# A change to a kernel

A Trainium2 kernel in raw Bass. Each change is traced through the code before it is run; then its result is given, and at the end why.

## The inputs

From the reference program:

~~~python
kernel_name = 'mk_metaformer_d1_conv_nhwc256_r2_9c6d52'
~~~

The reference program's inputs, by name, type and shape:

~~~text
x: float32 [1, 256, 64, 128]
L0_conv_protein_pair: float32 [1, 256, 256, 64]
L0_conv_compound_pair: float32 [1, 64, 64, 64]
L0_conv_z_mask: float32 [1, 256, 64, 1]
L0_conv_ln_w: float32 [128]
L0_conv_ln_b: float32 [128]
L0_conv_lnc_w: float32 [64]
L0_conv_lnc_b: float32 [64]
L0_conv_gate_w: float32 [128, 64]
L0_conv_gate_b: float32 [64]
L0_conv_lin_w: float32 [128, 64]
L0_conv_lin_b: float32 [64]
L0_conv_eg_w: float32 [128, 128]
L0_conv_eg_b: float32 [128]
L0_conv_as_w: float32 [64, 128]
L0_conv_as_b: float32 [128]
L0_ffn_Wr: float32 [128, 8]
L0_ffn_br: float32 [8]
L0_ffn_ln_g: float32 [8, 128]
L0_ffn_ln_b: float32 [8, 128]
L0_ffn_W1: float32 [8, 128, 512]
L0_ffn_b1: float32 [8, 512]
L0_ffn_W2: float32 [8, 512, 128]
L0_ffn_b2: float32 [8, 128]
~~~

## The kernel

This version passes the check below. Parts that the changes do not touch are left out, as marked.

~~~python
import numpy as np
import concourse.bass as bass
from concourse import mybir
from contextlib import ExitStack
f32 = mybir.dt.float32
bf16 = mybir.dt.bfloat16
ALU = mybir.AluOpType
ACT = mybir.ActivationFunctionType
AX = mybir.AxisListType
P = 128
NP, NC, E, C = 256, 64, 128, 64
IC = NP // P
TG = 4
GROUPS = IC * NC // TG
GH = GROUPS // IC
XB = 4
# ... lines 17 to 33 stand in the diff
BATCHES = ((0, 0, NC), (1, 0, SPLIT), (1, SPLIT, NC))
AHEAD = 7
BIG = 3.0e38
f16 = mybir.dt.float16
i32 = mybir.dt.int32
u32 = mybir.dt.uint32
def pipeline(eng, count, unroll, stages, depth=2, before=None, after=None):
    longest = max(max(lag) if isinstance(lag, tuple) else lag for lag, _ in stages)
    peel = -(-(longest + depth) // unroll)
    def step(n, u, top):
        for lag, stage in stages:
            if isinstance(lag, tuple):
                at_work = [not isinstance(n, int) or 0 <= n - l < top for l in lag]
                if any(at_work):
                    stage(n, u, at_work)
                continue
            if isinstance(n, int) and not 0 <= n - lag < top:
                continue
            stage(n - lag, (u - lag) % unroll)
    for n in range(peel * unroll):
        if before and n % unroll == 0:
            before(n)
        step(n, n % unroll, count)
    if after:
        assert after[0] >= count - 1
    with eng.Fori(peel, count // unroll) as t:
        if before:
            before(t * unroll)
        for u in range(unroll):
            step(t * unroll + u, u, count)
    if after and after[0] == count - 1:
        after[1]()
    for n in range(count, count + longest):
        if before and n % unroll == 0:
            before(n)
        step(n, n % unroll, count)
        if after and after[0] == n:
            after[1]()
def wait_reuse(eng, sem, n, depth, base=0):
    if isinstance(n, int) and n < depth:
        if base:
# ... lines 75 to 82 stand in the diff
        def sem(name):
            return ctx.enter_context(nc.semaphore(name))
        PPb = sb("PPb", [P, P, IC * C])
        AB = sb("AB", [P, IC, C, NC])
# ... lines 87 to 90 left out
        rows = sb("rows", [P, NC, ROW])
        xr = rows[:, :, :].rearrange("p j r -> p (j r)")[:, 0:XS * TG * E].rearrange("p (s t e) -> p s t e", s=XS, t=TG)
        work = sb("work", [P, 5632])
# ... lines 94 to 120 left out
        ident = Wr_ident[:, NE:]
# ... lines 122 to 131 left out
        xk = ABTf[:, 0:2048].rearrange("p (s t e) -> p s t e", s=4, t=TG)
# ... lines 133 to 168 stand in the diff
        W1s = flat[:, 8192:12288].rearrange("p (e h) -> p e h", e=NE)
        W2s = flat[:, 12288:16384].rearrange("p (e k d) -> p e k d", e=NE, k=HC)
        b1r = CPz[0:1, :, :].rearrange("p c j -> p (c j)")
        ABf = AB[:, :, :, :].rearrange("p h c j -> p (h c j)")
# ... lines 173 to 196 stand in the diff
            "w_loaded u_loaded v_setup p_setup t_setup cp_loaded cp_done "
# ... lines 198 to 200 left out
            "x1T_psum x1T_copied x1_kept logit_psum logit_done "
# ... lines 202 to 208 stand in the diff
        g_loaded = [sem(f"g_loaded{u}") for u in range(4)]
        pp_loaded = [sem(f"pp_loaded{u}") for u in range(IC)]
# ... lines 211 to 219 stand in the diff
        block = ctx.enter_context(nc.Block())
        x3 = x.rearrange("o (p h) j e -> (o h) p j e", p=P)
        g4 = g_dram.rearrange("p (n q) -> p n q", n=GROUPS)
        NW, NV = 8, 9
        out_rows = out.rearrange("o i j e -> (o i j) e")
        @block.sync
        def _(sp):
# ... lines 227 to 231 left out
            def load_x(n, u):
                wait_reuse(sp, s.x_normP, n, XS)
                wait_reuse(sp, s.x_normA, n, XS)
                sp.dma_start(xr[:, u, :, :].rearrange("p t e -> p (t e)"),
                             xg[bass.ds(n // GH, 1), :, bass.ds(n % GH, 1), :].rearrange("h p n q -> p (h n q)")).then_inc(x_loaded[u], 16)
# ... lines 237 to 239 left out
                if u % 4 == 0:
                    for q in range(2):
                        sp.dma_start(CPraw[q * C:(q + 1) * C, bass.ds(n * 2, 8), :],
# ... lines 243 to 249 stand in the diff
                        sp.wait_ge(g_stored[v], 16 * (GROUPS // 4))
                else:
                    sp.wait_ge(s.tail_done, 1)
                sp.wait_ge(s.blk_done, 8 * (h + 1))
                def load_gates(n, u):
                    wait_reuse(sp, s.x1_kept, n, 4, GH * h)
                    wait_reuse(sp, s.x1T_psum, n, 4, GH * h)
                    sp.dma_start(gr[:, u, :, :].rearrange("p t e -> p (t e)"),
                                 g4[:, bass.ds(n + GH * h, 1), :].rearrange("p a q -> p (a q)")).then_inc(g_loaded[u], 16)
                    sp.dma_start(xk[:, u, :, :].rearrange("p t e -> p (t e)"),
                                 xg[h:h + 1, :, bass.ds(n, 1), :].rearrange("h p n q -> p (h n q)")).then_inc(g_loaded[u], 16)
# ... lines 261 to 264 left out
            sp.dma_start(W1s, W1.rearrange("e d h -> d e h")).then_inc(fw_loaded, 16)
            sp.dma_start(W2s, W2.rearrange("e (k p) d -> p e k d", p=P)).then_inc(fw_loaded, 16)
            sp.dma_start(b1r, b1.rearrange("(o e) d -> o (e d)", o=1)).then_inc(fw_loaded, 16)
# ... lines 268 to 282 stand in the diff
            sp.wait_ge(s.tbl_done, 1)
# ... lines 284 to 304 stand in the diff
            pool.memset(allone[:, :], 1.0).then_inc(s.p_setup, 1)
            pool.memset(meanw[:, :], 1.0 / P).then_inc(s.p_setup, 1)
            pool.memset(run[:, :], 0.0).then_inc(s.p_setup, 1)
            pool.wait_ge(s.p_setup, 10)
            pool.affine_select(out=ident[:, :], in_=ident[:, :], compare_op=ALU.not_equal, fill=1.0,
                               base=0, pattern=[[-1, P]], channel_multiplier=1).then_inc(s.p_setup, 1)
            pool.tensor_copy(K8[:, :], K8i).then_inc(s.p_setup, 1)
            pool.tensor_copy(IG[:, :], IGi[:, :]).then_inc(s.p_setup, 1)
            pool.tensor_copy(tau[:, :], taui[:, :]).then_inc(s.p_setup, 1)
            pool.affine_select(out=tri[:, :], in_=tri[:, :], compare_op=ALU.is_ge, fill=0.0,
                               base=-1, pattern=[[1, P]], channel_multiplier=-1).then_inc(s.p_setup, 1)
# ... lines 316 to 336 left out
            for h in range(IC):
# ... lines 338 to 355 left out
                def scatter(j0, j1):
                    for j in range(j0, j1):
                        pool.indirect_dma_start(row_dram, bass.IndirectOffsetOnAxis(ap=idx[:, j:j + 1], axis=0),
                                                rows[:, j, :], None).then_inc(scattered, 16)
                if h == 0:
                    pipeline(pool, GH, 2, [((0, X1LAG), power)])
                    pool.wait_ge(s.tail, 12)
                    set_keep(0)
                else:
                    for g in range(AHEAD):
                        move_rows(g)
# ... lines 367 to 372 stand in the diff
                            move_rows(AHEAD + i // 2)
                        if i == GH:
                            pool.wait_ge(s.tail_done, 2)
                        if i >= GH:
# ... lines 377 to 410 stand in the diff
            row = lambda a: a.rearrange("(o n) -> o n", o=1)
            with nc.allow_non_contiguous_dma(reason="vectors of weights"):
# ... lines 413 to 430 left out
            def norm_x(n, u):
# ... lines 432 to 435 left out
                for t in (2, 3):
                    c = u % XB * TG + t
                    i = act.activation(zh[:, u % 2, t, :], xr[:, u, t, :], ACT.Identity, bias=xsh[:, v, c:c + 1],
                                       scale=xrs[:, v, c:c + 1])
# ... lines 440 to 465 left out
            for h in range(IC):
# ... lines 467 to 501 left out
                def weights(b):
                    _, j0, j1 = BATCHES[b]
# ... lines 504 to 511 left out
                if h:
# ... lines 513 to 518 left out
                    act.activation(gbT, ps[7][:, 0:2 * NE], ACT.Copy).then_inc(s.gb_kept, 1)
                    act.wait_ge(s.gb_kept, 1)
                    for e in range(NE):
                        a = act.activation(Am[:, e, :], ident[:, :], ACT.Identity, bias=gbT[:, NE + e:NE + e + 1], scale=gbT[:, e:e + 1])
                    a.then_inc(s.am_done, 1)
                weights(2 * h)
# ... lines 525 to 547 stand in the diff
            def stat_x(b):
# ... lines 549 to 618 left out
            for n in range(GROUPS + 2):
# ... lines 620 to 624 left out
                    dve.memset(CPz[:, :, :], 0.0).then_inc(s.v_setup, 1)
# ... lines 626 to 632 stand in the diff
            def choose(b):
                h, j0, j1 = BATCHES[b]
                nj, c = j1 - j0, choices[b]
                tails = [TAIL * b]
                def tail(i):
                    i.then_inc(s.tail, 1)
                    tails[0] += 1
                    dve.wait_ge(s.tail, tails[0])
                over = lambda a, shape: a.rearrange("p (t o) -> p t o", o=1).broadcast_to(shape)
# ... lines 642 to 649 left out
                for r in range(2):
# ... lines 651 to 654 left out
                    if r == 0:
                        tail(dve.tensor_tensor(c.oh, k8, bc(c.m12[:, S1, :]), ALU.is_equal))
                        tail(dve.scalar_tensor_tensor(L[:, j0:j1, :], c.oh, -BIG, L[:, j0:j1, :], ALU.mult, ALU.add))
                dve.tensor_tensor(c.m12[:, DL, :], c.m12[:, M2, :], c.m12[:, M1, :], ALU.subtract)
# ... lines 659 to 673 stand in the diff
                tail(dve.tensor_copy(tot[:, :], c.rank[:, :, nj - 1:nj].rearrange("p g o -> p (g o)")))
                dve.tensor_scalar(c.base, IG[:, :], float(CAP), -1.0, ALU.mult, ALU.add)
                sh, dv = (rows[:, j0:j1, q:q + 1].rearrange("p j o -> p (j o)") for q in (SH, RS))
                tail(dve.tensor_tensor(sh, sh, dv, ALU.mult))
                dve.tensor_tensor(c.base, c.base, run[:, :], ALU.add)
# ... lines 679 to 695 stand in the diff
            for h in range(IC):
# ... lines 697 to 734 left out
                def deviations(i, u, at_work):
# ... lines 736 to 739 left out
                    if at_work[1]:
                        at = bass.ds((i - X1LAG - 1) * TG, TG)
# ... lines 742 to 756 left out
                def gate_b(n, u4):
# ... lines 758 to 762 left out
                    dve.tensor_tensor(gr[:, u4, :, :], gr[:, u4, :, :], xk[:, u4, :, :], ALU.add).then_inc(s.x1_done, 1)
# ... lines 764 to 767 left out
            def step(i):
# ... lines 769 to 801 stand in the diff
                fs[0] += 1
# ... lines 803 to 812 left out
            for r in range(3):
                fstep(dve.tensor_copy(b2p[:, r, :], b2s))
                if r < 2:
# ... lines 816 to 847 stand in the diff
            pe.wait_ge(s.v_setup, 2)
# ... lines 849 to 871 left out
                i.then_inc(s.proj_done, 1)
# ... lines 873 to 881 stand in the diff
                        pe.wait_ge(s.blk_done, 8 * h)
# ... lines 883 to 944 left out
                    pe.wait_ge(s.gb_kept, 1)
# ... lines 946 to 952 stand in the diff
            for e in range(NE):
# ... lines 954 to 956 left out
                pe.matmul(ps[e % 4][:, :], mean16, b1r[:, e * H:(e + 1) * H], start=False, stop=True).then_inc(s.ft_setup, 1)
# ... lines 958 to 1011 stand in the diff
    nc = bacc.Bacc("TRN2", target_bir_lowering=False, num_devices=1)
    arrays, args = {}, []
    for name in INS:
# ... lines 1015 to 1026 stand in the diff
    + ["L0_ffn_" + n for n in "Wr br ln_g ln_b W1 b1 W2 b2".split()]
~~~

## The check

Each version is built for the chip and then run in the instruction-level simulator with its race detector on. The run must end, and the outputs must be finite and agree with the reference within bounds. A version can fail by a data race, a semaphore race, a deadlock, NaN or inf, wrong values, a read of memory that it has not written, or a refusal by the build. The simulator fills memory that was never written with NaN and refuses most reads of bytes that still belong to an earlier tile.

## Change 1, to the kernel above

~~~diff
--- before.py
+++ after.py
@@ -17,17 +17,21 @@
 XS = 16
 NE, D, H = 8, 128, 512
 HC = H // P
-NPAIR = NE * (NE - 1) // 2
+NL = NE - 1
+NG = 2 * NL
 N = NP * NC
 RB = 2
 TR = RB * P
 CAP = N + TR
 CT = CAP // TR
-RING = 4
-TILES = -(-((N + NPAIR * (TR - 1)) // TR) // RING) * RING
+RING = 10
+TP = -(-((N + NL * (TR - 1)) // TR) // RING) * RING
+ROWS = NL * CAP + TR
 SCALE = 16.0
 ROW = D + 8
-R1, RS, SH, WLO, WHI, TOK = range(D, D + 6)
+R1, RS, SH, WLO, WHI, TOK, POS = range(D, D + 7)
+XN = ROW
+ROW2 = ROW + D
 X1LAG = 4
 STEPS = GH + X1LAG
 SPLIT = 28
@@ -75,8 +79,29 @@
             eng.wait_ge(sem, base)
         return
     eng.wait_ge(sem, n + (base - depth + 1))
+def two_lists(eng, stages, before=None):
+    longest = max(lag for lag, _ in stages)
+    assert longest + 2 <= RING and TP % RING == 0
+    for p in range(2):
+        first = p * TP
+        def fixed(t0, t1):
+            for t in range(t0, t1):
+                if before and t % RING == 0:
+                    before(first + t)
+                for lag, stage in stages:
+                    if 0 <= t - lag < TP:
+                        n = first + t - lag
+                        stage(n, n % RING, n // RING, p)
+        fixed(0, RING)
+        with eng.Fori(first // RING + 1, (first + TP) // RING) as i:
+            if before:
+                before(i * RING)
+            for v in range(RING):
+                for lag, stage in stages:
+                    stage(i * RING + (v - lag), (v - lag) % RING, i + (v - lag) // RING, p)
+        fixed(TP, TP + longest)
 def build(nc, x, pp, cp, z_mask, ln_w, ln_b, lnc_w, lnc_b, gate_w, gate_b, lin_w, lin_b, eg_w, eg_b,
-          as_w, as_b, Wr, br, ffn_g, ffn_b, W1, b1, W2, b2, pairs, out, g_dram, row_dram):
+          as_w, as_b, Wr, br, ffn_g, ffn_b, W1, b1, W2, b2, out, g_dram, row_dram, row2_dram):
     with ExitStack() as ctx:
         def sb(name, shape, dt=f32):
             return ctx.enter_context(nc.sbuf_tensor(name, shape, dt))
@@ -133,36 +158,35 @@
         L = work[:, 3072:3584].rearrange("p (j e) -> p j e", e=NE)
         M1, M2, S1, S2, DL, LT, PA, PB, PT, PID = range(10)
         idx = sb("idx", [P, NC], u32)
-        tot = sb("tot", [P, NPAIR], bf16)
-        run = sb("run", [P, NPAIR])
-        IG = sb("IG", [P, NPAIR])
-        IGi = work[:, 5568:5568 + NPAIR].bitcast(i32)
-        pairT = sb("pairT", [P, 2, NPAIR])
+        tot = sb("tot", [P, NG], bf16)
+        run = sb("run", [P, NG])
+        IG = sb("IG", [P, NG])
+        IGi = work[:, 5568:5568 + NG].bitcast(i32)
         tri = sb("tri", [P, P], bf16)
         allone = sb("allone", [P, P], bf16)
         meanw = sb("meanw", [P, P])
-        pad = work[:, 1536:1536 + RB * ROW].rearrange("p (b r) -> p b r", b=RB)
         tokid = sb("tokid", [P, IC, NC], i32)
         tau = sb("tau", [P, 1])
         taui = work[:, 5608:5609].bitcast(i32)
-        nti = work[:, 0:2 * NPAIR].bitcast(i32).rearrange("p (v g) -> p v g", v=2)
-        ntf = work[:, 64:64 + 8 * NPAIR].rearrange("p (v g) -> p v g", v=8)
+        nti = work[:, 0:2 * NG].bitcast(i32).rearrange("p (v g) -> p v g", v=2)
+        ntf = work[:, 64:64 + 8 * NG].rearrange("p (v g) -> p v g", v=8)
         Q = work[:, 320:328]
         gbM = sb("gbM", [2 * NE, 2 * NE])
-        TAIL, FSTEPS = 27, 16
-        first_row = work[0:1, 512:512 + P].bitcast(i32)
-        experts = work[0:1, 768:768 + 2 * P + 4].bitcast(i32).rearrange("p (n v) -> p n v", v=2)
+        TAIL, FSTEPS = 25, 16
+        EL = 4
+        first_row = work[0:1, 512:512 + 2 * TP].bitcast(i32)
+        experts = work[0:1, 768:768 + EL + 2 * TP + RING].bitcast(i32)
         class Choice:
             def __init__(self, space, nj, eqs, oh, rank, ohp, keep, m12, base):
                 def take(start, size):
                     return space[:, start:start + size]
                 self.eqs = take(eqs, NE * nj).rearrange("p (j e) -> p j e", e=NE)
                 self.oh = take(oh, NE * nj).rearrange("p (j e) -> p j e", e=NE)
-                self.rank = take(rank, NPAIR * nj).rearrange("p (g j) -> p g j", g=NPAIR)
-                self.ohp = take(ohp, NPAIR * nj // 2).bitcast(bf16).rearrange("p (g j) -> p g j", g=NPAIR)
-                self.keep = take(keep, NPAIR * nj // 2).bitcast(bf16).rearrange("p (g j) -> p g j", g=NPAIR)
+                self.rank = take(rank, NG * nj).rearrange("p (g j) -> p g j", g=NG)
+                self.ohp = take(ohp, NG * nj // 2).bitcast(bf16).rearrange("p (g j) -> p g j", g=NG)
+                self.keep = take(keep, NG * nj // 2).bitcast(bf16).rearrange("p (g j) -> p g j", g=NG)
                 self.m12 = take(m12, 10 * nj).rearrange("p (v j) -> p v j", v=10)
-                self.base = take(base, NPAIR)
+                self.base = take(base, NG)
         flat = PPb[:, :, :].rearrange("p a b -> p (a b)")
         W1h = flat[:, 0:4096].bitcast(f16).rearrange("p (e r h) -> p e r h", e=NE, r=2)
         W2h = flat[:, 4096:8192].bitcast(f16).rearrange("p (e r k d) -> p e r k d", e=NE, r=2, k=HC)
@@ -173,24 +197,25 @@
         b2s = ABf[0:1, 0:NE * D]
         b2p = ABf[0:1, 1024:2560].bitcast(bf16).rearrange("p (r n) -> p r n", r=3)
         b2K = ABf[:, 2560:3072].bitcast(bf16)
-        nk = NPAIR * SPLIT // 2
+        nk = NG * SPLIT // 2
         at = 4480 + 2 * NE * SPLIT
         choices = [Choice(work, NC, 0, 512, 1024, 2816, 3712, 4608, 5376),
                    Choice(ABf, SPLIT, 4480, 4480 + NE * SPLIT, at, at + 2 * nk, at + 3 * nk, at + 4 * nk, at + 4 * nk + 10 * SPLIT),
                    Choice(work, NC - SPLIT, 0, 512, 1024, 2816, 3712, 4608, 5376)]
-        at += 4 * nk + 10 * SPLIT + NPAIR
-        choices[2].keep = ABf[:, at:at + NPAIR * (NC - SPLIT) // 2].bitcast(bf16).rearrange("p (g j) -> p g j", g=NPAIR)
+        at += 4 * nk + 10 * SPLIT + NG
+        choices[2].keep = ABf[:, at:at + NG * (NC - SPLIT) // 2].bitcast(bf16).rearrange("p (g j) -> p g j", g=NG)
+        at += NG * (NC - SPLIT) // 2
+        pad = ABf[:, at:at + RB * ROW2].rearrange("p (b r) -> p b r", b=RB)
+        assert at + RB * ROW2 <= IC * C * NC
         gbn = ABf[0:2 * NE, 3072:3200]
         gbT = ABf[:, 3200:3216]
         Am = ABf[:, 3328:4352].rearrange("p (e m) -> p e m", e=NE)
         Hf = ABf[:, 0:2 * RB * H].rearrange("p (e q h) -> p e q h", e=2, q=2)
-        Hp = ABf[:, 4096:8192].bitcast(f16).rearrange("p (s r k t) -> p s r k t", s=4, r=2, k=HC)
+        Hp = rows[:, :, :].rearrange("p j r -> p (j r)")[:, 0:RING // 2 * 2 * H].bitcast(f16).rearrange(
+            "p (s r k t) -> p s r k t", s=RING // 2, r=2, k=HC)
         Bf = B[:, :, :].rearrange("p j c -> p (j c)")
-        Rw = Bf[:, 0:RING * RB * ROW].rearrange("p (s b r) -> p s b r", s=RING, b=RB)
-        xn = Bf[:, 1088:2112].rearrange("p (s b d) -> p s b d", s=RING, b=RB)
-        xTp = Bf[:, 2112:2624].bitcast(f16).rearrange("p (s r t) -> p s r t", s=2, r=2)
-        acc = Bf[:, 2624:3648].rearrange("p (s b d) -> p s b d", s=RING, b=RB)
-        token = Bf[:, 3648:3648 + RING * RB].bitcast(u32).rearrange("p (s b) -> p s b", s=RING)
+        xTp = Bf[:, 0:RING // 2 * TR].bitcast(f16).rearrange("p (s r t) -> p s r t", s=RING // 2, r=2)
+        Rw = flat[:, 8192:8192 + RING * RB * ROW2].rearrange("p (s b r) -> p s b r", s=RING, b=RB)
         mean16 = ABf[0:1, 4352:4480]
         ps = [ctx.enter_context(nc.psum_tensor(f"ps{i}", [P, 512], f32)) for i in range(8)]
         S = {n: sem(n) for n in (
@@ -202,7 +227,7 @@
             "rs_kept tail w_given rank_psum keep_set tail_done "
             "table Q_done tbl_psum cnt_done tbl_done pads_out pad_set "
             "gbM_step f_step ft_setup gb_kept am_done w1_high w2_high b3f_dma "
-            "norm_next token_next store_next token_kept xn_done xT_psum xT_hi xT_lo y_first y_done".split())}
+            "store_next xn_done xT_psum xT_hi xT_lo y_psum y_done".split())}
         s = type("S", (), S)
         x_loaded = [sem(f"x_loaded{u}") for u in range(XS)]
         g_stored = [sem(f"g_stored{u}") for u in range(4)]
@@ -211,9 +236,7 @@
         moved = [sem(f"moved{u}") for u in range(4)]
         scattered = sem("scattered")
         fw_loaded = sem("fw_loaded")
-        h_psum, h_done = ([sem(f"{name}{q}") for q in range(4)] for name in ("h_psum", "h_done"))
-        h_parts = [sem(f"h_parts{q}") for q in range(4)]
-        y_psum = [sem(f"y_psum{e}") for e in range(2)]
+        h_psum, h_done, h_parts = ([sem(f"{name}{q}") for q in range(2)] for name in ("h_psum", "h_done", "h_parts"))
         r_loaded = [sem(f"r_loaded{u}") for u in range(RING)]
         o_stored = [sem(f"o_stored{u}") for u in range(RING)]
         HB = (2, 3, 6, 7)
@@ -243,7 +266,6 @@
                                      cpv[:, bass.ds(n * 2, 8), :]).then_inc(s.cp_loaded, 16)
             for n in range(GROUPS):
                 load_x(n, n % XS)
-            sp.dma_start(pairT[:, :, :], pairs.rearrange("(o r) g -> o r g", o=1).broadcast_to([P, 2, NPAIR])).then_inc(s.cp_loaded, 16)
             for h in range(IC):
                 if h == 0:
                     for v in range(4):
@@ -268,15 +290,17 @@
             sp.dma_start(gbn[0:NE, :], ffn_g).then_inc(fw_loaded, 16)
             sp.dma_start(gbn[NE:, :], ffn_b).then_inc(fw_loaded, 16)
             sp.dma_start(b2s, b2.rearrange("(o e) d -> o (e d)", o=1)).then_inc(fw_loaded, 16)
-            sp.wait_ge(s.pad_set, 3)
-            sp.dma_start(row_dram[NPAIR * CAP:NPAIR * CAP + TR, :].rearrange("(p b) r -> p b r", b=RB), pad).then_inc(s.pads_out, 16)
+            sp.wait_ge(s.pad_set, 2)
+            lists = ((row_dram, ROW), (row2_dram, ROW2))
+            for rows_of, width in lists:
+                sp.dma_start(rows_of[NL * CAP:ROWS, :].rearrange("(p b) r -> p b r", b=RB), pad[:, :, 0:width]).then_inc(s.pads_out, 16)
             sp.wait_ge(s.cnt_done, 1)
-            with sp.Fori(0, NPAIR // 4) as quad:
-                _, counts = nc.values_load_multi_w_load_instructions(nti[0:1, 1, bass.ds(quad * 4, 4)], [mybir.EngineType.SP],
+            for v, (rows_of, width) in enumerate(lists):
+                _, counts = nc.values_load_multi_w_load_instructions(nti[0:1, 1, v * NL:(v + 1) * NL], [mybir.EngineType.SP],
                                                                      min_val=0, max_val=N)
-                for k in range(4):
-                    sp.dma_start(row_dram[bass.ds((quad * 4 + k) * CAP + counts[k], TR), :].rearrange("(p b) r -> p b r", b=RB),
-                                 pad).then_inc(s.pads_out, 16)
+                for g in range(NL):
+                    sp.dma_start(rows_of[bass.ds(counts[g] + g * CAP, TR), :].rearrange("(p b) r -> p b r", b=RB),
+                                 pad[:, :, 0:width]).then_inc(s.pads_out, 16)
             sp.wait_ge(s.f_step, FSTEPS)
             for r in range(3):
                 sp.dma_start(b2K[r:r + 1, :], b2p[:, r, :]).then_inc(s.b3f_dma, 16)
@@ -284,21 +308,23 @@
             for u in range(4):
                 sp.wait_ge(moved[u], 16 * NC // 4)
             sp.wait_ge(scattered, 16 * NC)
-            sp.wait_ge(s.pads_out, 16 * (NPAIR + 1))
-            def load_tile(n, u):
-                if not isinstance(n, int) or n >= RING:
-                    sp.wait_ge(s.y_done, n - (RING - 1))
-                    sp.wait_ge(s.token_kept, n - (RING - 1))
-                first = sp.value_load(first_row[:, bass.ds(n, 1)], min_val=0, max_val=NPAIR * CT)
-                sp.dma_start(Rw[:, u, :, :].rearrange("p b r -> p (b r)"),
-                             row_dram[bass.ds(first * TR, TR), :].rearrange("(p b) r -> p (b r)", b=RB)).then_inc(r_loaded[u], 16)
-            pipeline(sp, TILES, RING, [(0, load_tile)], depth=RING)
+            sp.wait_ge(s.pads_out, 16 * (NG + 2))
+            def load_tile(n, u, c, p):
+                if isinstance(n, int) and n == TP:
+                    for v in range(RING):
+                        sp.wait_ge(o_stored[v], 16 * RB * (TP // RING))
+                elif not isinstance(n, int) or n >= RING:
+                    sp.wait_ge(o_stored[u], c * (16 * RB))
+                first = sp.value_load(first_row[:, bass.ds(n, 1)], min_val=0, max_val=NL * CT)
+                rows_of, width = lists[p]
+                sp.dma_start(Rw[:, u, :, 0:width], rows_of[bass.ds(first * TR, TR), :].rearrange("(p b) r -> p b r", b=RB)).then_inc(r_loaded[u], 16)
+            two_lists(sp, [(0, load_tile)])
         @block.gpsimd
         def _(pool):
             pool.memset(half[:, :], -0.5).then_inc(s.p_setup, 1)
             pool.memset(ident[:, :], 0.0).then_inc(s.p_setup, 1)
             pool.iota(K8i[:, :], pattern=[[-1, NE]], base=NE, channel_multiplier=0).then_inc(s.p_setup, 1)
-            pool.iota(IGi[:, :], pattern=[[1, NPAIR]], base=0, channel_multiplier=0).then_inc(s.p_setup, 1)
+            pool.iota(IGi[:, :].rearrange("p (l g) -> p l g", l=2), pattern=[[0, 2], [1, NL]], base=0, channel_multiplier=0).then_inc(s.p_setup, 1)
             pool.iota(taui[:, :], pattern=[[0, 1]], base=0, channel_multiplier=1).then_inc(s.p_setup, 1)
             pool.iota(tokid[:, :, :], pattern=[[NC, IC], [1, NC]], base=0, channel_multiplier=IC * NC).then_inc(s.p_setup, 1)
             pool.memset(tri[:, :], 1.0).then_inc(s.p_setup, 1)
@@ -367,6 +393,9 @@
                     pool.wait_ge(s.blk_done, 16)
                     set_keep(1)
                     set_keep(2)
+                    pool.memset(pad[:, :, :], 0.0).then_inc(s.pad_set, 1)
+                    pool.wait_ge(s.pad_set, 1)
+                    pool.memset(pad[:, :, TOK:POS + 1].bitcast(i32), 1 << 20).then_inc(s.pad_set, 1)
                     for i in range(STEPS):
                         power(i, i % 2, [i < GH, i >= X1LAG])
                         if i % 2 == 0 and AHEAD + i // 2 < GH:
@@ -377,34 +406,22 @@
                             scatter(TG * (i - GH), TG * (i - GH + 1))
                     scatter(TG * X1LAG, SPLIT)
                     pool.wait_ge(s.tail_done, 3)
-                    pool.memset(pad[:, :, 0:TOK], 0.0).then_inc(s.pad_set, 1)
-                    pool.memset(pad[:, :, TOK + 1:], 0.0).then_inc(s.pad_set, 1)
-                    pool.memset(pad[:, :, TOK:TOK + 1].bitcast(i32), 1 << 20).then_inc(s.pad_set, 1)
                     scatter(SPLIT, NC)
             last_token = pool.to_reg(N - 1)
-            def norm_tile(n, u):
-                pool.wait_ge(r_loaded[u], (n // RING) * 16 + 16)
-                wait_reuse(pool, s.xT_psum, n, RING)
-                pool.sem_inc(s.norm_next, 1)
-                for b in range(RB):
-                    i = pool.tensor_scalar(xn[:, u, b, :], Rw[:, u, b, 0:D], Rw[:, u, b, RS:RS + 1], Rw[:, u, b, SH:SH + 1], ALU.mult, ALU.add)
-                i.then_inc(s.xn_done, 1)
-            def keep_token(n, u):
-                pool.wait_ge(r_loaded[u], (n // RING) * 16 + 16)
-                if not isinstance(n, int) or n >= RING:
-                    pool.wait_ge(o_stored[u], (n // RING) * 16 * RB)
-                pool.sem_inc(s.token_next, 1)
-                pool.tensor_copy(token[:, u, :], Rw[:, u, :, TOK:TOK + 1].rearrange("p b o -> p (b o)").bitcast(u32)).then_inc(s.token_kept, 1)
-            def store_tile(n, u):
-                pool.wait_ge(s.token_kept, n + 1)
+            last_row = pool.to_reg(ROWS - 1)
+            def store_tile(n, u, c, p):
                 pool.wait_ge(s.y_done, n + 1)
                 pool.sem_inc(s.store_next, 1)
                 for b in range(RB):
-                    pool.indirect_dma_start(out_rows, bass.IndirectOffsetOnAxis(ap=token[:, u, b:b + 1], axis=0),
-                                            acc[:, u, b, :], None, bounds_check=last_token, oob_is_err=False).then_inc(o_stored[u], 16)
-            pipeline(pool, TILES, RING, [(0, norm_tile), (2, keep_token), (3, store_tile)], depth=RING)
+                    if p == 0:
+                        pool.indirect_dma_start(row2_dram, bass.IndirectOffsetOnAxis(ap=Rw[:, u, b, POS:POS + 1].bitcast(u32), axis=0),
+                                                Rw[:, u, b, :], None, bounds_check=last_row, oob_is_err=False).then_inc(o_stored[u], 16)
+                    else:
+                        pool.indirect_dma_start(out_rows, bass.IndirectOffsetOnAxis(ap=Rw[:, u, b, TOK:TOK + 1].bitcast(u32), axis=0),
+                                                Rw[:, u, b, 0:D], None, bounds_check=last_token, oob_is_err=False).then_inc(o_stored[u], 16)
+            two_lists(pool, [(0, store_tile)])
             for u in range(RING):
-                pool.wait_ge(o_stored[u], 16 * RB * (TILES // RING))
+                pool.wait_ge(o_stored[u], 16 * RB * (2 * TP // RING))
         @block.scalar
         def _(act):
             col = lambda a: a.rearrange("(p o) -> p o", o=1)
@@ -525,23 +542,21 @@
             for e in range(NE):
                 act.wait_ge(s.ft_setup, e + 2)
                 act.activation(W1h[:, e, 0, :], ps[e % 4][:, :], ACT.Copy).then_inc(s.w1_high, 1)
-            def xT_high(n, u):
+            def xT_high(n, u, c, p):
                 act.wait_ge(s.xT_psum, n + 1)
-                if not isinstance(n, int) or n >= 2:
-                    act.wait_ge(h_psum[3], n - 1)
-                act.activation(xTp[:, u % 2, 0, :], ps[u % 2][:, 0:TR], ACT.Copy).then_inc(s.xT_hi, 1)
-            def gelus(n, u, e):
-                high = Hp[:, (2 * u + e) % 4, 0, :, :].rearrange("p k t -> p (k t)")
-                if not isinstance(n, int) or n >= 2:
-                    act.wait_ge(y_psum[e], n - 1)
+                act.activation(xTp[:, u % 5, 0, :], ps[u % 2][:, 0:TR], ACT.Copy).then_inc(s.xT_hi, 1)
+            def gelus(n, u, c, p):
+                high = Hp[:, u % 5, 0, :, :].rearrange("p k t -> p (k t)")
+                if not isinstance(n, int) or n >= 5:
+                    act.wait_ge(s.y_psum, n - 4)
                 for q in range(2):
-                    act.wait_ge(h_psum[2 * e + q], n + 1)
-                    if not isinstance(n, int) or n >= 1:
-                        act.wait_ge(h_parts[2 * e + q], n)
-                    full = ps[HB[2 * e + q]][:, :]
-                    act.activation(Hf[:, e, q, :], full, ACT.Gelu, scale=1.0 / SCALE)
-                    act.activation(high[:, q * H:(q + 1) * H], full, ACT.Gelu, scale=1.0 / SCALE).then_inc(h_done[2 * e + q], 1)
-            pipeline(act, TILES, RING, [(0, xT_high), (1, lambda n, u: gelus(n, u, 0)), (1, lambda n, u: gelus(n, u, 1))])
+                    act.wait_ge(h_psum[q], n + 1)
+                    if not isinstance(n, int) or n >= 2:
+                        act.wait_ge(h_parts[q], n - 1)
+                    full = ps[HB[2 * (u % 2) + q]][:, :]
+                    act.activation(Hf[:, u % 2, q, :], full, ACT.Gelu, scale=1.0 / SCALE)
+                    act.activation(high[:, q * H:(q + 1) * H], full, ACT.Gelu, scale=1.0 / SCALE).then_inc(h_done[q], 1)
+            two_lists(act, [(0, xT_high), (2, gelus)])
         @block.vector
         def _(dve):
             dve.memset(asz[:, :, :], 0.0).then_inc(s.v_setup, 1)
@@ -626,7 +641,7 @@
                 if n >= 2:
                     ab_x(n - 2)
             dve.wait_ge(s.v_setup, 6)
-            dve.wait_ge(s.cp_loaded, 16 * (2 * GROUPS // 4 + 1))
+            dve.wait_ge(s.cp_loaded, 16 * (2 * GROUPS // 4))
             for q in range(2):
                 lo, hi = q * C, (q + 1) * C
                 dve.tensor_copy(CPz[lo:hi, q::2, :], CPraw[lo:hi, :, q::2].rearrange("k j c -> k c j")).then_inc(s.cp_done, 1)
@@ -659,15 +674,15 @@
                 dve.tensor_tensor(c.m12[:, PA, :], c.m12[:, S1, :], c.m12[:, S2, :], ALU.max)
                 dve.tensor_tensor(c.m12[:, PB, :], c.m12[:, S1, :], c.m12[:, S2, :], ALU.min)
                 tail(dve.tensor_tensor(c.m12[:, LT, :], c.m12[:, S1, :], c.m12[:, S2, :], ALU.is_gt))
-                dve.tensor_scalar(c.m12[:, PT, :], c.m12[:, PA, :], -0.5, 1.5, ALU.mult, ALU.add)
+                dve.tensor_scalar(c.m12[:, PT, :], c.m12[:, PA, :], -1.0, float(NE), ALU.mult, ALU.add)
+                dve.tensor_scalar(c.m12[:, PID, :], c.m12[:, PB, :], -1.0, float(NE - 1), ALU.mult, ALU.add)
                 tail(dve.tensor_scalar(c.m12[:, LT, :], c.m12[:, LT, :], -2.0, 1.0, ALU.mult, ALU.add))
-                dve.tensor_tensor(c.m12[:, PT, :], c.m12[:, PT, :], c.m12[:, PA, :], ALU.mult)
                 tail(dve.tensor_tensor(c.m12[:, DL, :], c.m12[:, DL, :], c.m12[:, LT, :], ALU.mult))
-                tail(dve.tensor_tensor(c.m12[:, PID, :], c.m12[:, PT, :], c.m12[:, PB, :], ALU.subtract))
-                tail(dve.tensor_scalar(c.m12[:, PID, :], c.m12[:, PID, :], float(NPAIR - 1), None, ALU.add))
-                gj = [P, NPAIR, nj]
-                tail(dve.tensor_tensor(c.ohp, c.m12[:, PID, :].rearrange("p (o j) -> p o j", o=1).broadcast_to(gj),
-                                       over(IG[:, :], gj), ALU.is_equal))
+                gj, lj = [P, NG, nj], [P, NL, nj]
+                for v, group in ((0, PT), (1, PID)):
+                    i = dve.tensor_tensor(c.ohp[:, v * NL:(v + 1) * NL, :], c.m12[:, group, :].rearrange("p (o j) -> p o j", o=1).broadcast_to(lj),
+                                          over(IG[:, v * NL:(v + 1) * NL], lj), ALU.is_equal)
+                tail(i)
                 dve.wait_ge(s.keep_set, 2 * b + 2)
                 fl = lambda a: a.rearrange("p g j -> p (g j)")
                 tail(dve.tensor_tensor_scan(fl(c.rank), fl(c.keep), fl(c.ohp), 0.0, ALU.mult, ALU.add))
@@ -679,17 +694,21 @@
                 tail(dve.tensor_scalar(sh, sh, -1.0, 1.0, ALU.mult, ALU.add))
                 dve.wait_ge(s.rank_psum, b + 1)
                 if h == 0:
-                    dve.memset(rows[:, :, TOK + 1:], 0.0)
+                    dve.memset(rows[:, :, POS + 1:], 0.0)
                 dve.tensor_copy(rows[:, j0:j1, TOK:TOK + 1].rearrange("p j o -> p (j o)").bitcast(i32), tokid[:, h, j0:j1])
-                dve.tensor_tensor(run[:, :], run[:, :], ps[7][:, 64:64 + NPAIR], ALU.add)
-                tail(dve.tensor_tensor(c.base, c.base, ps[7][:, 0:NPAIR], ALU.add))
+                dve.tensor_tensor(run[:, :], run[:, :], ps[7][:, 64:64 + NG], ALU.add)
+                tail(dve.tensor_tensor(c.base, c.base, ps[7][:, 0:NG], ALU.add))
+                if b == len(BATCHES) - 1:
+                    dve.tensor_copy(nti[:, 1, :], run[:, :]).then_inc(s.cnt_done, 1)
                 tail(dve.tensor_tensor(c.rank, c.rank, over(c.base, gj), ALU.add))
                 tail(dve.tensor_tensor(c.rank, c.rank, c.ohp, ALU.mult))
-                tail(dve.tensor_reduce(c.m12[:, PT, :], c.rank.rearrange("p g j -> p j g"), AX.X, ALU.add))
+                dve.tensor_reduce(c.m12[:, PT, :], c.rank[:, 0:NL, :].rearrange("p g j -> p j g"), AX.X, ALU.add)
+                tail(dve.tensor_reduce(c.m12[:, PID, :], c.rank[:, NL:, :].rearrange("p g j -> p j g"), AX.X, ALU.add))
                 if h:
                     for u in range(4):
                         dve.wait_ge(moved[u], 16 * NC // 4)
-                tail(dve.tensor_copy(idx[:, j0:j1], c.m12[:, PT, :]))
+                dve.tensor_copy(idx[:, j0:j1], c.m12[:, PT, :])
+                tail(dve.tensor_copy(rows[:, j0:j1, POS:POS + 1].rearrange("p j o -> p (j o)").bitcast(u32), c.m12[:, PID, :]))
                 assert tails[0] == TAIL * (b + 1), tails
                 dve.wait_ge(s.w_given, b + 1)
                 dve.tensor_scalar(rows[:, j0:j1, WLO:WHI + 1], rows[:, j0:j1, WLO:WHI + 1], 1.0 / SCALE, None, ALU.mult).then_inc(s.tail_done, 1)
@@ -769,33 +788,31 @@
                 i.then_inc(s.table, 1)
                 steps[0] += 1
                 dve.wait_ge(s.table, steps[0])
-            NT_, ENDS, ONES, CMP, TMP, OHG, T2 = range(7)
-            dve.tensor_copy(nti[:, 1, :], run[:, :]).then_inc(s.cnt_done, 1)
-            dve.memset(ntf[:, ONES, :], 1.0)
+            NT_, ENDS, KEEP, CMP, TMP = range(5)
+            by_list = lambda a: a.rearrange("p (l g) -> p l g", l=2)
+            dve.memset(ntf[:, KEEP, :], 1.0)
             step(dve.tensor_scalar(ntf[:, NT_, :], run[:, :], float(TR - 1), None, ALU.add))
+            dve.memset(ntf[:, KEEP, NL:NL + 1], 0.0)
             step(dve.tensor_copy(nti[:, 0, :], ntf[:, NT_, :]))
             step(dve.tensor_scalar(nti[:, 0, :], nti[:, 0, :], TR.bit_length() - 1, None, ALU.arith_shift_right))
             step(dve.tensor_copy(ntf[:, NT_, :], nti[:, 0, :]))
-            step(dve.tensor_tensor_scan(ntf[:, ENDS, :], ntf[:, ONES, :], ntf[:, NT_, :], 0.0, ALU.mult, ALU.add))
-            q = lambda k: Q[:, k:k + 1]
+            step(dve.tensor_tensor_scan(ntf[:, ENDS, :], ntf[:, KEEP, :], ntf[:, NT_, :], 0.0, ALU.mult, ALU.add))
+            dve.memset(experts, 0)
             step(dve.tensor_scalar(ntf[:, CMP, :], ntf[:, ENDS, :], tau[:, :], None, ALU.is_le))
             step(dve.tensor_tensor(ntf[:, TMP, :], ntf[:, CMP, :], ntf[:, ENDS, :], ALU.mult))
-            dve.tensor_reduce(q(3), ntf[:, CMP, :], AX.X, ALU.add)
-            step(dve.tensor_reduce(q(4), ntf[:, TMP, :], AX.X, ALU.max))
-            dve.tensor_scalar(ntf[:, OHG, :], IG[:, :], q(3), None, ALU.is_equal)
-            step(dve.tensor_scalar(q(0), q(3), float(CT), None, ALU.mult))
-            dve.tensor_tensor(ntf[:, TMP, :], ntf[:, OHG, :], pairT[:, 0, :], ALU.mult)
-            dve.tensor_tensor(ntf[:, T2, :], ntf[:, OHG, :], pairT[:, 1, :], ALU.mult)
-            step(dve.tensor_tensor(q(0), q(0), tau[:, :], ALU.add))
-            dve.tensor_reduce(q(1), ntf[:, TMP, :], AX.X, ALU.add)
-            dve.tensor_reduce(q(2), ntf[:, T2, :], AX.X, ALU.add)
-            step(dve.tensor_tensor(q(0), q(0), q(4), ALU.subtract))
-            step(dve.tensor_scalar(q(0), q(0), float(NPAIR * CT), None, ALU.min))
+            dve.tensor_reduce(Q[:, 4:6], by_list(ntf[:, CMP, :]), AX.X, ALU.add)
+            step(dve.tensor_reduce(Q[:, 6:8], by_list(ntf[:, TMP, :]), AX.X, ALU.max))
+            step(dve.tensor_scalar(Q[:, 0:2], Q[:, 4:6], float(CT), tau[:, :], ALU.mult, ALU.add))
+            for v in range(2):
+                dve.tensor_scalar(Q[:, 2 + v:3 + v], Q[:, 4 + v:5 + v], float(v), float(NE - 1), ALU.add, ALU.min)
+            step(dve.tensor_tensor(Q[:, 0:2], Q[:, 0:2], Q[:, 6:8], ALU.subtract))
+            step(dve.tensor_scalar(Q[:, 0:2], Q[:, 0:2], float(NL * CT), None, ALU.min))
             dve.sem_inc(s.Q_done, 1)
             dve.wait_ge(s.tbl_psum, 1)
-            dve.memset(experts[:, 0:2, :], 0)
-            dve.tensor_copy(first_row, ps[6][0:1, 0:P])
-            dve.tensor_copy(experts[:, 2:, :], ps[6][0:1, P:3 * P].rearrange("p (v n) -> p n v", v=2)).then_inc(s.tbl_done, 1)
+            for table, at in ((first_row, 0), (experts[:, EL:EL + 2 * TP], 2 * P)):
+                i = dve.tensor_copy(table.rearrange("p (l n) -> p l n", l=2),
+                                    ps[6][0:1, at:at + 2 * P].rearrange("p (l n) -> p l n", l=2)[:, :, 0:TP])
+            i.then_inc(s.tbl_done, 1)
             fs = [0]
             def fstep(i):
                 i.then_inc(s.f_step, 1)
@@ -816,32 +833,34 @@
                     fstep(dve.tensor_tensor(b2s, b2s, b2p[:, r, :], ALU.subtract))
             fstep(dve.memset(b2K, 0.0))
             assert fs[0] == FSTEPS, fs
-            def xT_low(n, u):
+            def norm(n, u, c, p):
+                if p == 0:
+                    dve.wait_ge(r_loaded[u], c * 16 + 16)
+                    for b in range(RB):
+                        i = dve.tensor_scalar(Rw[:, u, b, XN:], Rw[:, u, b, 0:D], Rw[:, u, b, RS:RS + 1], Rw[:, u, b, SH:SH + 1],
+                                              ALU.mult, ALU.add)
+                    i.then_inc(s.xn_done, 1)
+            def xT_low(n, u, c, p):
                 dve.wait_ge(s.xT_hi, n + 1)
-                dve.tensor_tensor(xTp[:, u % 2, 1, :], ps[u % 2][:, 0:TR], xTp[:, u % 2, 0, :], ALU.subtract).then_inc(s.xT_lo, 1)
-            def low(n, u, e):
-                high, rest = (Hp[:, (2 * u + e) % 4, r, :, :].rearrange("p k t -> p (k t)") for r in range(2))
-                if not isinstance(n, int) or n >= 2:
-                    dve.wait_ge(y_psum[e], n - 1)
+                dve.tensor_tensor(xTp[:, u % 5, 1, :], ps[u % 2][:, 0:TR], xTp[:, u % 5, 0, :], ALU.subtract).then_inc(s.xT_lo, 1)
+            def low(n, u, c, p):
+                high, rest = (Hp[:, u % 5, r, :, :].rearrange("p k t -> p (k t)") for r in range(2))
+                if not isinstance(n, int) or n >= 5:
+                    dve.wait_ge(s.y_psum, n - 4)
                 for q in range(2):
                     part = slice(q * H, (q + 1) * H)
-                    dve.wait_ge(h_done[2 * e + q], n + 1)
-                    dve.tensor_tensor(rest[:, part], Hf[:, e, q, :], high[:, part], ALU.subtract).then_inc(h_parts[2 * e + q], 1)
-            def mix(n, u, e):
-                dve.wait_ge(y_psum[e], n + 1)
-                if e == 0:
-                    if not isinstance(n, int) or n >= RING:
-                        dve.wait_ge(o_stored[u], (n // RING) * 16 * RB)
-                else:
-                    dve.wait_ge(s.y_first, n + 1)
+                    dve.wait_ge(h_done[q], n + 1)
+                    dve.tensor_tensor(rest[:, part], Hf[:, u % 2, q, :], high[:, part], ALU.subtract).then_inc(h_parts[q], 1)
+            def mix(n, u, c, p):
+                dve.wait_ge(s.y_psum, n + 1)
+                if p:
+                    dve.wait_ge(r_loaded[u], c * 16 + 16)
+                share = WHI if p else WLO
                 for b in range(RB):
-                    i = dve.scalar_tensor_tensor(acc[:, u, b, :], ps[4 + e][:, b * D:(b + 1) * D], Rw[:, u, b, WLO + e:WLO + e + 1],
-                                                 Rw[:, u, b, 0:D] if e == 0 else acc[:, u, b, :], ALU.mult, ALU.add)
-                i.then_inc(s.y_done if e else s.y_first, 1)
-            def part(f, e):
-                return lambda n, u: f(n, u, e)
-            pipeline(dve, TILES, RING, [(0, xT_low), (1, part(low, 0)), (2, part(mix, 0)),
-                                     (1, part(low, 1)), (2, part(mix, 1))], depth=4)
+                    i = dve.scalar_tensor_tensor(Rw[:, u, b, 0:D], ps[4 + u % 2][:, b * D:(b + 1) * D], Rw[:, u, b, share:share + 1],
+                                                 Rw[:, u, b, 0:D], ALU.mult, ALU.add)
+                i.then_inc(s.y_done, 1)
+            two_lists(dve, [(0, norm), (1, xT_low), (3, low), (5, mix)])
         @block.tensor
         def _(pe):
             pe.wait_ge(s.p_setup, 15)
@@ -873,9 +892,9 @@
             pipeline(pe, GROUPS, 4, [(0, zT_x), (1, proj)])
             pe.wait_ge(s.ab_done, GROUPS)
             def ranks(b):
-                pe.wait_ge(s.tail, TAIL * b + 20)
-                pe.matmul(ps[7][:, 0:NPAIR], tri[:, :], tot[:, :], start=True, stop=True)
-                pe.matmul(ps[7][:, 64:64 + NPAIR], allone[:, :], tot[:, :], start=True, stop=True).then_inc(s.rank_psum, 1)
+                pe.wait_ge(s.tail, TAIL * b + 18)
+                pe.matmul(ps[7][:, 0:NG], tri[:, :], tot[:, :], start=True, stop=True)
+                pe.matmul(ps[7][:, 64:64 + NG], allone[:, :], tot[:, :], start=True, stop=True).then_inc(s.rank_psum, 1)
             for h in range(IC):
                 for m in range(C // 2 // 4):
                     if h:
@@ -946,7 +965,7 @@
                 if h:
                     ranks(2)
             pe.wait_ge(s.Q_done, 1)
-            for k in range(3):
+            for k in range(4):
                 i = pe.matmul(ps[6][0:1, k * P:(k + 1) * P], Q[:, k:k + 1], ident[:, :], start=True, stop=True)
             i.then_inc(s.tbl_psum, 1)
             pe.wait_ge(s.am_done, 1)
@@ -958,54 +977,53 @@
             pe.wait_ge(s.f_step, FSTEPS)
             pe.wait_ge(s.b3f_dma, 48)
             pe.wait_ge(s.tbl_done, 1)
-            def xT(n, u):
-                pe.wait_ge(s.xn_done, n + 1)
+            def xT(n, u, c, p):
+                if p:
+                    pe.wait_ge(r_loaded[u], c * 16 + 16)
+                else:
+                    pe.wait_ge(s.xn_done, n + 1)
                 wait_reuse(pe, s.xT_lo, n, 2)
                 for b in range(RB):
-                    i = pe.transpose(ps[u % 2][:, b * P:(b + 1) * P], xn[:, u, b, :], ident[:, :])
+                    i = pe.transpose(ps[u % 2][:, b * P:(b + 1) * P], Rw[:, u, b, XN:], ident[:, :])
                 i.then_inc(s.xT_psum, 1)
             chosen = []
-            def load_experts(n):
+            def load_experts(t):
                 _, chosen[:] = nc.values_load_multi_w_load_instructions(
-                    experts[:, bass.ds(n, RING + 2), :].rearrange("p n v -> p (n v)"), [mybir.EngineType.PE],
-                    min_val=0, max_val=NE - 1,
-                    skip_runtime_bounds_check_because="each is an expert of the pairs' table, or the zero before them")
-            def up(n, u, e):
-                x_ = chosen[((u + 1) % RING + 1) * 2 + e]
+                    experts[:, bass.ds(t, RING + EL)], [mybir.EngineType.PE], min_val=0, max_val=NE - 1,
+                    skip_runtime_bounds_check_because="each is an expert of a list's table, or the zero before and behind them")
+            def up(n, u, c, p):
+                x_ = chosen[(u + 2) % RING + EL - 2]
                 pe.wait_ge(s.xT_lo, n + 1)
                 w = lambda r, k: W1h[:, bass.ds(x_, 1), r, k * P:(k + 1) * P].rearrange("p a m -> p (a m)")
                 for k in range(HC):
-                    q = 2 * e + k // 2
-                    if k % 2 == 0 and (not isinstance(n, int) or n >= 1):
-                        pe.wait_ge(h_done[q], n)
-                    o = ps[HB[q]][:, k % 2 * TR:(k % 2 + 1) * TR]
-                    pe.matmul(o, w(0, k), xTp[:, u % 2, 0, :], start=True, stop=False)
-                    pe.matmul(o, w(0, k), xTp[:, u % 2, 1, :], start=False, stop=False)
-                    i = pe.matmul(o, w(1, k), xTp[:, u % 2, 0, :], start=False, stop=True)
+                    q = k // 2
+                    if k % 2 == 0 and (not isinstance(n, int) or n >= 2):
+                        pe.wait_ge(h_done[q], n - 1)
+                    o = ps[HB[2 * (u % 2) + q]][:, k % 2 * TR:(k % 2 + 1) * TR]
+                    pe.matmul(o, w(0, k), xTp[:, u % 5, 0, :], start=True, stop=False)
+                    pe.matmul(o, w(0, k), xTp[:, u % 5, 1, :], start=False, stop=False)
+                    i = pe.matmul(o, w(1, k), xTp[:, u % 5, 0, :], start=False, stop=True)
                     if k % 2:
                         i.then_inc(h_psum[q], 1)
-            def down(n, u, e):
-                hs = (2 * u + e) % 4
-                x_ = chosen[(u + 2) % RING * 2 + e]
-                if not isinstance(n, int) or n >= 1:
-                    pe.wait_ge(s.y_first if e == 0 else s.y_done, n)
-                o = lambda b: ps[4 + e][:, b * D:(b + 1) * D]
+            def down(n, u, c, p):
+                x_ = chosen[(u + 4) % RING + EL - 4]
+                if not isinstance(n, int) or n >= 2:
+                    pe.wait_ge(s.y_done, n - 1)
+                o = lambda b: ps[4 + u % 2][:, b * D:(b + 1) * D]
                 w = lambda r, k: W2h[:, bass.ds(x_, 1), r, k, :].rearrange("p a d -> p (a d)")
-                hk = lambda r, k, b: Hp[:, hs, r, k, b * P:(b + 1) * P]
-                pe.matmul(ps[4 + e][:, 0:RB * D], allone[:, :],
+                hk = lambda r, k, b: Hp[:, u % 5, r, k, b * P:(b + 1) * P]
+                pe.matmul(ps[4 + u % 2][:, 0:RB * D], allone[:, :],
                           b2K[:, bass.ds(x_ * D, D)].rearrange("p (b d) -> p b d", b=1).broadcast_to([P, RB, D]), start=True, stop=False)
                 for k in range(HC):
                     if k % 2 == 0:
-                        pe.wait_ge(h_parts[2 * e + k // 2], n + 1)
+                        pe.wait_ge(h_parts[k // 2], n + 1)
                     for b in range(RB):
                         pe.matmul(o(b), hk(0, k, b), w(0, k), start=False, stop=False)
                         pe.matmul(o(b), hk(1, k, b), w(0, k), start=False, stop=False)
                     for b in range(RB):
                         i = pe.matmul(o(b), hk(0, k, b), w(1, k), start=False, stop=(k == HC - 1 and b == RB - 1))
-                i.then_inc(y_psum[e], 1)
-            def part(f, e):
-                return lambda n, u: f(n, u, e)
-            pipeline(pe, TILES, RING, [(0, xT), (1, part(up, 0)), (2, part(down, 0)), (1, part(up, 1)), (2, part(down, 1))], before=load_experts)
+                i.then_inc(s.y_psum, 1)
+            two_lists(pe, [(0, xT), (2, up), (4, down)], before=load_experts)
 def kernel(**inputs):
     import concourse.bacc as bacc
     from concourse.bass_utils import run_bass_kernel_spmd as run
@@ -1015,12 +1033,11 @@
         a = np.ascontiguousarray(inputs[name])
         arrays["in_" + name] = a
         args.append(nc.dram_tensor("in_" + name, a.shape, f32, kind="ExternalInput").ap())
-    arrays["pairs"] = np.array([(a, b) for a in range(NE) for b in range(a + 1, NE)], np.float32).T.copy()
-    args.append(nc.dram_tensor("pairs", (2, NPAIR), f32, kind="ExternalInput").ap())
     out = nc.dram_tensor("out", (1, NP, NC, E), f32, kind="ExternalOutput").ap()
     g_dram = nc.dram_tensor("g_dram", (P, IC * NC * E), f32, kind="Internal").ap()
-    row_dram = nc.dram_tensor("row_dram", (NPAIR * CAP + TR, ROW), f32, kind="Internal").ap()
-    build(nc, *args, out, g_dram, row_dram)
+    row_dram = nc.dram_tensor("row_dram", (ROWS, ROW), f32, kind="Internal").ap()
+    row2_dram = nc.dram_tensor("row2_dram", (ROWS, ROW2), f32, kind="Internal").ap()
+    build(nc, *args, out, g_dram, row_dram, row2_dram)
     r = run(nc, [arrays], core_ids=[0])
     return r.results[0]["out"]
 INS = ["x"] + ["L0_conv_" + n for n in "protein_pair compound_pair z_mask ln_w ln_b lnc_w lnc_b gate_w gate_b lin_w lin_b eg_w eg_b as_w as_b".split()] \
~~~

### Trace

1. The diff, in order.
- Constants: `NG = 14`, `RING = 10`, `TP`, `ROWS`, column `POS`, `XN = 136`, `ROW2 = 264`.
- New `two_lists`, replacing `pipeline` for the FFN. `pairs` is dropped and `row2_dram` added.
- `tot/run/IG` become 14 wide; `pad` moves into `ABf`; `Hp` into `rows`; `Rw` into `flat[8192:]`; `xTp` into `Bf[0:]`; `xn`, `acc` and `token` go.
- Semaphores: `h_*` become pairs, `y_psum` single, `r_loaded/o_stored` ten each.
- SP: pads for two DRAM lists, and a new `load_tile`. Pool: early pad memsets, and `store_tile` only. ACT, DVE and PE: FFN stages for one expert per tile. DVE: `choose` and the tile table. PE: four table matmuls, `tail` wait 18.

2. Sizes. N = 16384 and TR = 256. (16384 + 7·255)/256 rounds up to 71, so TP = 80. At most 70 tiles can be needed per list, and 80 is under the 128 rows of `tau`. CAP = 16640, CT = 65, ROWS = 7·16640 + 256 = 116736. The largest tile start is 455·256 = 116480, and adding 256 gives exactly ROWS. The last pad store starts at most at 6·16640 + 16384 = 116224, so it fits too.

3. `two_lists` by hand. For p=0, `fixed(0, 10)` gives t=0..9, the loop has i=1..7 (t=10..79), then the drain. For p=1, first=80 and i=9..15. With v=0 and lag 2, i=1: n=8, u=8, c=1+(-1)=0, which agrees with 8//10. Slots `u % 2` and `u % 5` follow n, because 10 is divisible by both.

4. Experts. Entry j after `load_experts(t)` is tile t−4+j. `up` at step v has u=(v−2)%10, so `(u + 2) % RING + EL - 2` = v+2, which is tile t+v−2. `down` gets index v, tile t+v−4. The p=1 drain reads from t=160 to 174, which is `EL + 2 * TP + RING`. The ends are zeroed by `dve.memset(experts, 0)` before the table copies.

5. `choose`. `K8` is 8−e, so PT = 8−max is the smaller expert (0..6), and PID = 7−min is the larger minus one (0..6). `IG` holds 0..6 twice. Do PT and PID reach the compare unwaited? `tail(... LT ...)` follows them, closing that. Tails: tot was number 20 and two PID steps before it vanished, giving 18, as `TAIL * b + 18` says; the total 27 becomes 25. The wait at tail 12 precedes LT (13) and does not move.

6. POS bytes: `rows[:, :, POS + 1:]` zeroes column 135, and the copy into POS fills 134 for each batch, after `moved` when h=1. All 136 columns are written before `tail_done`. In pass 0 `norm` fills 136..263, so the 264-column store reads nothing unwritten.

7. Table. `KEEP` is 0 at column 7, so the scan restarts for list 1. Its two memsets are separated by a waited step. `Q[:, 2:4]` is count+v capped at 7, so list 0 gives expert g and list 1 expert g+1. Four 128-column matmuls fill exactly one bank; each start clears bits and not data, as the Trainium skill's PSUM page states, so earlier quarters survive. The copies take columns 0 and 256 onward, matching Q0..1 and Q2..3.

8. The early `nti[:, 1, :]` write lands at work 14..27, inside `choices[2].eqs`. The printed later steps do not use `eqs`; whether ACT's `weights` does stands in omitted lines. `run` was written before the waited `base` add on the same in-order engine.

9. Overlays. `pad` is at 6258..6786 of 8192: choice 1 ends at 6006 and keep 2 at 6258. Its memset comes after `pool.wait_ge(s.blk_done, 16)`. Does `Hp` in `rows` race the scatters? SP waits `moved` and `scattered` before tile 0, and ACT's first `Hp` write follows via r_loaded, xn_done, PE and h_psum. Does `Rw` (8192..13472) overwrite W1s/W2s while they are read? SP waits `f_step` 16 and `tbl_done`. That count includes the splits of both weights by the visible pattern, though ten of the steps are in omitted lines.

10. Pads. `pads_out` reaches 2+14 = 16 stores, equal to `NG + 2`. TOK and POS of 1<<20 exceed both bounds, and shares are zero. Pad bytes of both DRAM lists land before any tile is loaded. `cp_loaded` drops the one removed DMA: 16 remain, 16·16.

11. Ring reuse. `load_tile` for tile 10 waits `o_stored[0]` ≥ 32: both stores of tile 0. Only one tile per slot is in flight, so partial counts of a later DMA cannot satisfy it; the skill's DMA page makes the full count mean the data landed. The store followed `y_done`, which followed PE's read of XN. At n=80 all ten slots must reach 256, i.e. 8 tiles × 32, so every row2 write has landed before list 1 is read. The final Pool wait is 32·16 = 512.

12. The removed ACT wait on `h_psum` in `xT_high`: can ACT overwrite xTp slot n%5 while `up(n-5)` reads it? PE issues `xT(n)` after `up(n-3)`, and matmuls complete in program order per the skill's TensorE page. ACT has also already waited `h_psum` in `gelus(n-3)`. That suspicion is answered.

13. Other slots. `Hf[n%2]` waits `h_parts` n−1; `Hp` slot n%5 waits `y_psum` n−4 on ACT and DVE; the HB banks wait `h_done` n−1; ps[4+n%2] waits `y_done` n−1; ps[0/1] waits `xT_lo` n−1. Each is the completion of the previous holder. `down` opens both halves with a single start.

14. Deadlock. PE step t needs DVE through norm(t), and otherwise step t−1. DVE step t−1 needs ACT and PE at t−2. ACT step t needs PE step t and DVE t−1. Loads need mix ten tiles back, at DVE step t−5. No cycle appears; the drain of list 0 needs no load of list 1.

15. Operands. `mix` reads one PSUM tensor and writes in place to SBUF; `norm` takes two fp32 pointer scalars on DVE. Pool's indirect DMA takes its offset from a [P,1] slice of `Rw`, loaded under a wait that reaches Pool through `y_done`. SBUF use shrinks.

16. Forecast: no fault found on the printed lines. The riskiest access is `Rw` laid over the raw weights, closed by `sp.wait_ge(s.f_step, FSTEPS)`; next is row2 read after scatter, closed by the `o_stored` waits at `n == TP`. The version is expected to pass, with residual risk in omitted lines and register pressure.

Verdict before the run: it passes the check (chance of passing: 77 in 100).

### Result

The version passed the check. It also gave the right result on a Trainium2 chip.

## Why change 1 passed

A near version deadlocked:

~~~text
DeadlockException: Deadlock detected!
simulate(): machine quiescent with 7 timeline(s) still parked — deadlock:
  Core 0: PL waits for DVE, DVE waits for ACT, ACT waits for PE, PE waits for SP, SP waits for PL.
  The program has branches, so an instruction said to be still to come may never run.
  Core 0: PL is stuck at I-2255 (EventSemaphore, just before kernel.py:416): y_done (Sem170) is 66 and must be >= 67. DVE I-7102 (TensorScalarPtr, kernel.py:859) would add 1, but comes 5 instructions after I-7094, where DVE is stuck; 23 more instructions would add to it.
[cut]
~~~

From that version to this one:

~~~diff
--- before.py
+++ after.py
@@ -83,15 +83,16 @@
     longest = max(lag for lag, _ in stages)
     assert longest + 2 <= RING and TP % RING == 0
-    def fixed(t0, t1):
-        for t in range(t0, t1):
-            if before and t % RING == 0:
-                before(t)
-            for lag, stage in stages:
-                n = t - lag
-                if 0 <= n < 2 * TP:
-                    stage(n, n % RING, n // RING, n // TP)
-    fixed(0, RING)
     for p in range(2):
-        with eng.Fori(p * TP // RING + 1, (p + 1) * TP // RING) as i:
+        first = p * TP
+        def fixed(t0, t1):
+            for t in range(t0, t1):
+                if before and t % RING == 0:
+                    before(first + t)
+                for lag, stage in stages:
+                    if 0 <= t - lag < TP:
+                        n = first + t - lag
+                        stage(n, n % RING, n // RING, p)
+        fixed(0, RING)
+        with eng.Fori(first // RING + 1, (first + TP) // RING) as i:
             if before:
                 before(i * RING)
@@ -99,5 +100,5 @@
                 for lag, stage in stages:
                     stage(i * RING + (v - lag), (v - lag) % RING, i + (v - lag) // RING, p)
-        fixed((p + 1) * TP, (p + 1) * TP + (longest if p else RING))
+        fixed(TP, TP + longest)
 def build(nc, x, pp, cp, z_mask, ln_w, ln_b, lnc_w, lnc_b, gate_w, gate_b, lin_w, lin_b, eg_w, eg_b,
           as_w, as_b, Wr, br, ffn_g, ffn_b, W1, b1, W2, b2, out, g_dram, row_dram, row2_dram):
~~~

The riskiest place is the seam between the two lists. `load_tile` at `n == TP` waits on all ten `o_stored` semaphores for `16 * RB * (TP // RING)`, so the first load of list 1 needs every store of list 0. The stores need `y_done`, so each engine must finish list 0 before it blocks on list 1. `fixed(TP, TP + longest)` with `if 0 <= t - lag < TP` does that: it drains one list's late stages and starts no stage of the next.

`TP` is 70: 18169 // 256 is 70, already a multiple of 10. The near version's `fixed((p + 1) * TP, ...)` ran both lists together under `0 <= n < 2 * TP`. At t = 70 PE met `xT(70)`, which waits on `r_loaded`, ahead of `down(66)`. `down(65)` had run at t = 69, so `y_done` could reach 66, the printed value. Pool's `store_tile` for tile 66 needs 67. From the code, DVE is likely parked in `xT_low(70)` and ACT in `xT_high(70)`. The message's ring PL, DVE, ACT, PE, SP, PL matches.

The rule comes from the code, with the message confirming it: each engine meets its waits in program order, so no wait for list 1 may precede list 0 work that it depends on. The version passed in the simulator, and the separate chip run also gave the right result.

The trace in hindsight. The forecast was right. Step 14's "the drain of list 0 needs no load of list 1" decided it, with step 11's `n == TP` wait; the near run confirms that this was the sensitive point.

False: step 2, "rounds up to 71, so TP = 80": the inner division floors to 70, so TP = 70. Step 3, "i=1..7 (t=10..79)" and "first=80 and i=9..15": i=1..6 (t=10..69), first=70, i=8..13. Step 4, "from t=160 to 174": entries 140 up to the bound 154. Step 11, "At n=80 all ten slots must reach 256, i.e. 8 tiles × 32": n=70, 224, 7 tiles; "32·16 = 512": 448.

Steps 8 and 9 rested partly on left-out lines; the pass settles their doubts for this run.

To carry over. When one pipelined loop is split into two passes with a full wait between them, check that every engine drains the first pass's lagged stages before its first wait on the second. Evaluate the trip-count expression by its parentheses before running the seam by hand.
